# A change to a kernel

A Trainium2 kernel in Tile for eight cores. Each change is traced through the code before it is run; then its result is given, and at the end why.

## The inputs

From the reference program:

~~~python
kernel_name = 'mk_flamingo_gated_d1_seqx_r8_79acd5'
~~~

The reference program's inputs, by name, type and shape, before any split over the cores:

~~~text
x: bfloat16 [2, 512, 128]
ctx_1024: bfloat16 [2, 154, 128]
g_xattn: bfloat16 [1]
g_ffn: bfloat16 [1]
L0_xattn_Wq: bfloat16 [128, 128]
L0_xattn_Wk: bfloat16 [128, 128]
L0_xattn_Wv: bfloat16 [128, 128]
L0_xattn_Wo: bfloat16 [128, 128]
L0_ffn_Wr: bfloat16 [128, 8]
L0_ffn_W1: bfloat16 [8, 128, 512]
L0_ffn_b1: bfloat16 [8, 512]
L0_ffn_W2: bfloat16 [8, 512, 128]
L0_ffn_b2: bfloat16 [8, 128]
~~~

## The kernel

This version passes the check below.

~~~python
import numpy as np
import ml_dtypes
import concourse.bass as bass
import concourse.tile as tile
from concourse import mybir
from concourse.kernels.custom_comms.operand import DstId, remote_transfer
from concourse.libnrt import ArmIdentity, get_fabric
BF = mybir.dt.bfloat16
F32 = mybir.dt.float32
U32 = mybir.dt.uint32
U16 = mybir.dt.uint16
ACTF = mybir.ActivationFunctionType
ALU = mybir.AluOpType
AX = mybir.AxisListType
NEG = -1.0e30
BIG = 1.0e38
_ARMS = [ArmIdentity(k, n=128) for k in range(128)]
_PA = {a.logical: a.pa for a in _ARMS}
GROUPS = [list(range(8))]
def input_shard_spec():
    return {
        "x": ("core_a", ("core_b", "hbm"), None),
        "ctx_1024": ("core_a", None, None),
    }
def _pa(logical):
    return _PA[logical]
def _mask(src, dst):
    return get_fabric().get_dma_mask(src.rid, int(src.se_id), dst.rid, int(dst.se_id))
def _key_order():
    return np.array([2 * p + s for s in range(2) for p in range(77)])
def _token_order():
    return np.array([8 * p + t for t in range(8) for p in range(16)])
def _static_table():
    t = np.zeros((128, 525), np.float32)
    eye = np.eye(128, dtype=np.float32)
    t[:, 0:128] = -eye
    t[:, 128:256] = eye
    t[:, 256:384] = eye - 1.0 / 128.0
    tok = _token_order()
    t[:, 384:512] = tok[:, None] <= tok[None, :]
    for j in range(4):
        t[26 * j:26 * j + 26, 512 + j] = 1.0
    t[:, 516:524] = np.arange(8, dtype=np.float32)[None, :]
    root = np.sqrt(128.0 * 1e-5)
    t[:, 524] = root
    for row in (0, 1):
        col = t[:, 524].astype(ml_dtypes.bfloat16).astype(np.float64)
        t[:, 524] = col
        t[row, 524] += 128.0 * (root - col.mean())
    return t.astype(ml_dtypes.bfloat16)
def _core_table():
    order = _key_order()
    out = np.zeros((8, 128, 538), np.float32)
    for core in range(8):
        q = 128 * (core % 4) + np.arange(128)
        ok = order[None, :] <= q[:, None]
        m = np.where(ok, 0.0, NEG)
        out[core, :, 0:154] = m
        out[core, :, 154:282] = m[:, :128].T
        out[core, :, 282:410] = np.where(ok, BIG, 0.0)[:, :128].T
        out[core, 0:8, 410:538] = (np.arange(8) < core)[:, None]
    return out.astype(ml_dtypes.bfloat16)
def kernel(tc, ins, outs):
    nc = tc.nc
    out = outs[0]
    ET = mybir.EngineType
    stat_d = nc.inline_tensor(_static_table(), name="stat_tab")
    core_d = nc.inline_tensor(_core_table(), name="core_tab")
    with tc.sbuf_pool(name="sb", bufs=1) as sb, tc.psum_pool(name="ps", bufs=1) as ps:
        cnts = sb.tile([128, 16], BF, name="cnts")
        every = sb.tile([128, 8, 128], BF, name="every")
        nc.gpsimd.memset(every[:], 0.0)
        with tc.manual_schedule(engines={ET.PE, ET.DVE, ET.Activation, ET.SP, ET.Pool}):
            _body(tc, ins, out, sb, ps, stat_d, core_d, cnts, every)
def _body(tc, ins, out, sb, ps, stat_d, core_d, cnts, every):
    nc = tc.nc
    pe, dve, act, pool = nc.tensor, nc.vector, nc.scalar, nc.gpsimd
    x_in = ins["x"]
    ctx_in = ins["ctx_1024"]
    Wq, Wk, Wv, Wo = (ins["L0_xattn_" + n] for n in ("Wq", "Wk", "Wv", "Wo"))
    Wr, W1, b1, W2, b2 = (ins["L0_ffn_" + n] for n in ("Wr", "W1", "b1", "W2", "b2"))
    def sbt(shape, dt, name):
        return sb.tile(shape, dt, name=name)
    home = dict(ctxT_p=0, wkT_p=1, xcT_p=2, wqT_p=3, xT_p=7, rb1_p=5, kT_p=0, qr_p=1, s_p0=2, s_p1=3, s_p2=4,
                wvT_p=1, mix=1, t_p0=6, t_p1=5, t_p2=7, t_p3=6, t_p4=5, t_p5=0, t_p6=2, wo2_p=3,
                oA_p=7, oB_p=4, oT_p=6, xr_p=5, cnt_p=0, x1c_p=0, warm=7)
    for e, b in ((0, 2), (2, 3), (3, 7), (4, 4), (5, 6), (6, 1), (1, 5), (7, 0)):
        home["h_p%d" % e] = b
    def pst(shape, name, dt=F32, bank=None):
        bank = home[name] if bank is None else bank
        return ps.tile(shape, dt, name=name, tag="bank%d" % bank)
    def by_half(t):
        return t[:].rearrange("c (t p) -> c p t", p=16)
    def in_order(t):
        return t[:].rearrange("c (p t) -> c p t", p=16)
    x_sb = sbt([128, 128], BF, "x_sb")
    ctx_sb = sbt([77, 2, 128], BF, "ctx_sb")
    wq_sb = sbt([128, 128], BF, "wq_sb")
    wk_sb = sbt([128, 128], BF, "wk_sb")
    wv_sb = sbt([128, 128], BF, "wv_sb")
    wo_sb = sbt([128, 128], BF, "wo_sb")
    wr_sb = sbt([128, 8], BF, "wr_sb")
    w1_sb = sbt([128, 8, 512], BF, "w1_sb")
    w2_sb = sbt([128, 8, 4, 128], BF, "w2_sb")
    b1_sb = sbt([128, 8, 4], BF, "b1_sb")
    b2_sb = sbt([128, 128], BF, "b2_sb")
    g_sb = sbt([128, 2], BF, "g_sb")
    stat = sbt([128, 525], BF, "stat")
    core = sbt([128, 538], BF, "core")
    negI = stat[:, 0:128]
    eyecen = stat[:, 128:384]
    cen = stat[:, 256:384]
    triu = stat[:, 384:512]
    jmask = stat[0:104, 512:516]
    iota8 = stat[:, 516:524]
    epscol = stat[:, 524:525]
    maskq = core[:, 0:154]
    maskqr = core[:, 128:154]
    maskm = core[:, 154:282]
    maskmin = core[:, 282:410]
    gate = core[:, 410:538]
    act.preload_act_table(ACTF.Exp)
    pool.dma_start(out=ctx_sb[:], in_=ctx_in[0].rearrange("(p s) c -> p s c", s=2))
    nc.sync.dma_start(out=x_sb[:], in_=x_in[0])
    nc.sync.dma_start(out=wk_sb[:], in_=Wk[:, :])
    pid = act.partition_id()
    act.dma_start(out=core[:], in_=core_d[bass.ds(pid, 1), :, :].rearrange("a p f -> (a p) f"))
    nc.sync.dma_start(out=wq_sb[:], in_=Wq[:, :])
    nc.sync.dma_start(out=wv_sb[:], in_=Wv[:, :])
    nc.sync.dma_start(out=stat[:], in_=stat_d[:, :])
    nc.sync.dma_start(out=wo_sb[:], in_=Wo[:, :])
    nc.sync.dma_start(out=wr_sb[:], in_=Wr[:, :])
    nc.sync.dma_start(out=g_sb[:, 0:1], in_=ins["g_xattn"][0:1].unsqueeze(0).to_broadcast([128, 1]))
    nc.sync.dma_start(out=g_sb[:, 1:2], in_=ins["g_ffn"][0:1].unsqueeze(0).to_broadcast([128, 1]))
    nc.sync.dma_start(out=w1_sb[:], in_=W1.rearrange("e d f -> d e f"))
    nc.sync.dma_start(out=b1_sb[:], in_=b1.rearrange("e (p c) -> p e c", c=4))
    zero = sbt([128, 512], BF, "zero")
    dve.memset(zero[:].bitcast(F32), 0.0)
    st1 = sbt([128, 9], F32, "st1")
    dve.memset(st1[:, 6:8], 0.0)
    dve.memset(st1[:, 8:9], 128.0 * 1e-5)
    ident = sbt([128, 128], BF, "ident")
    pool.affine_select(out=ident[:], in_=zero[:, 0:128], compare_op=ALU.not_equal, fill=1.0, base=0,
                       pattern=[[-1, 128]], channel_multiplier=1)
    mhalf = sbt([128, 1], F32, "mhalf")
    pool.memset(mhalf[:], -0.5)
    hm0 = sbt([128, 16], F32, "hm0")
    pool.memset(hm0[:], 1.0)
    hm1 = sbt([128, 16], F32, "hm1")
    pool.affine_select(out=hm1[:], in_=hm0[:], compare_op=ALU.is_ge, fill=0.0, base=0,
                       pattern=[[-8, 16]], channel_multiplier=1)
    hm = sbt([128, 16], F32, "hm")
    pool.affine_select(out=hm[:], in_=hm1[:], compare_op=ALU.is_ge, fill=0.0, base=7,
                       pattern=[[8, 16]], channel_multiplier=-1)
    hd = sbt([128, 8], F32, "hd")
    pool.tensor_tensor(out=hd[:, 0:2], in0=hm[:, 8:10], in1=hm[:, 0:2], op=ALU.subtract)
    pool.tensor_copy(hd[:, 2:3], hm[:, 10:11])
    pool.tensor_tensor(out=hd[:, 3:8], in0=hm[:, 11:16], in1=hm[:, 2:7], op=ALU.subtract)
    krem = sbt([128, 4, 128], BF, "krem")
    pool.memset(krem[:, :, 104:128], 0.0)
    mxr = sbt([128, 4, 128], BF, "mxr")
    pool.memset(mxr[:, :, 104:128], 0.0)
    ones = sbt([128, 128], BF, "ones")
    dve.memset(ones[:], 1.0)
    inv = sbt([128, 128], BF, "inv")
    dve.memset(inv[:], 1.0 / 128.0)
    vaug = sbt([128, 16, 9], BF, "vaug")
    dve.memset(vaug[:, :, 8:9], 1.0)
    vrem = sbt([104, 16, 9], BF, "vrem")
    dve.memset(cnts[:], 0.0)
    qhi = sbt([128, 128], BF, "qhi")
    dve.memset(qhi[0:64, :], 0.0)
    wtb = sbt([128, 128], BF, "wtb")
    dve.memset(wtb[:], 0.0)
    dve.memset(b2_sb[:], 0.0)
    nc.sync.dma_start(out=b2_sb[0:16, :], in_=b2[:, :].unsqueeze(0).to_broadcast([2, 8, 128]))
    nc.sync.dma_start(out=w2_sb[:], in_=W2.rearrange("e (p c) d -> p e c d", c=4))
    warm = pst([128, 512], "warm")
    def fill(n, cols=512):
        for _ in range(n):
            pe.matmul(warm[:, 0:cols], zero[:, 0:128], zero[:, 0:cols], start=True, stop=True)
    s2 = pst([128, 3, 154], "s_p2")
    pe.matmul(s2[:], zero[:, 0:128], zero[:, 0:462].rearrange("p (h k) -> p h k", h=3), start=True, stop=False,
              skip_group_check=True)
    fill(3)
    fill(1, 256)
    fill(1, 64)
    dve.bn_stats(st1[:, 0:6], x_sb[:])
    mv1 = sbt([128, 2], F32, "mv1")
    dve.bn_aggr(mv1[:], st1[:])
    rstd1 = sbt([128, 1], BF, "rstd1")
    pool.tensor_tensor(out=rstd1[:], in0=mv1[:, 1:2], in1=mhalf[:], op=ALU.pow)
    xcen = sbt([128, 128], BF, "xcen")
    dve.tensor_scalar(out=xcen[:], in0=x_sb[:], scalar1=mv1[:, 0:1], scalar2=None, op0=ALU.subtract)
    wkT_p = pst([128, 128], "wkT_p", BF)
    pe.transpose(wkT_p[:], wk_sb[:], ident[:])
    wkT = sbt([128, 128], BF, "wkT")
    act.copy(wkT[:], wkT_p[:])
    ctxT_p = pst([128, 2, 78], "ctxT_p", BF)
    for s in range(2):
        pe.transpose(ctxT_p[:, s, 0:77], ctx_sb[:, s, :], ident[0:77, 0:77])
    ctxT = sbt([128, 154], BF, "ctxT")
    act.copy(ctxT[:].rearrange("p (s k) -> p s k", s=2), ctxT_p[:, :, 0:77])
    fill(1, 64)
    wqT_p = pst([128, 128], "wqT_p", BF)
    pe.transpose(wqT_p[:], wq_sb[:], ident[:])
    wqT = sbt([128, 128], BF, "wqT")
    act.copy(wqT[:], wqT_p[:])
    xcT_p = pst([128, 128], "xcT_p", BF)
    pe.transpose(xcT_p[:], xcen[:], ident[:])
    xcT = sbt([128, 128], BF, "xcT")
    dve.tensor_copy(xcT[:], xcT_p[:])
    rb1_p = pst([128, 128], "rb1_p")
    pe.matmul(rb1_p[:], rstd1[:].to_broadcast([128, 128]), ident[:], start=True, stop=True)
    rb1s = sbt([128, 128], F32, "rb1s")
    dve.tensor_copy(rb1s[:], rb1_p[:])
    kT_p = pst([128, 154], "kT_p")
    pe.matmul(kT_p[:], wkT[:], ctxT[:], start=True, stop=True)
    kT = sbt([128, 154], BF, "kT")
    act.copy(kT[:], kT_p[:])
    xT_p = pst([128, 128], "xT_p", BF)
    pe.transpose(xT_p[:], x_sb[:], ident[:])
    xT = sbt([128, 128], BF, "xT")
    dve.tensor_copy(by_half(xT), in_order(xT_p))
    hp = sbt([128, 8, 2], BF, "hp")
    pool.tensor_copy(hp[:], hm[:, 0:8].unsqueeze(2).to_broadcast([128, 8, 2]))
    ctxr = sbt([128, 4, 26], BF, "ctxr")
    pool.tensor_copy(ctxr[:], ctxT[:, 128:154].unsqueeze(1).to_broadcast([128, 4, 26]))
    jm = sbt([104, 16], F32, "jm")
    pool.affine_select(out=jm[:].rearrange("p (r j) -> p r j", r=4), in_=hm0[0:104, :].rearrange("p (r j) -> p r j", r=4),
                       compare_op=ALU.is_ge, fill=0.0, base=0, pattern=[[0, 4], [-26, 4]], channel_multiplier=1)
    pool.affine_select(out=vrem[:, :, 8:9].rearrange("p (r j) d -> p r (j d)", r=4),
                       in_=jm[:].rearrange("p (r j) -> p r j", r=4),
                       compare_op=ALU.is_ge, fill=0.0, base=25, pattern=[[0, 4], [26, 4]], channel_multiplier=-1)
    qr_p = pst([128, 128], "qr_p")
    pe.matmul(qr_p[:], wqT[:], xcT[:], start=True, stop=True)
    qT = sbt([128, 128], BF, "qT")
    seen = sbt([1, 10], F32, "seen")
    dve.tensor_tensor(out=qT[:], in0=qr_p[:], in1=rb1s[:], op=ALU.mult)
    kblk = sbt([128, 16, 154], BF, "kblk")
    def hcol(h):
        return hm[:, h:h + 1] if h < 8 else hd[:, h - 8:h - 7]
    def kheads(h, n):
        dve.tensor_tensor(
            out=kblk[:, h:h + n, :].rearrange("p h (a b) -> p h a b", b=2),
            in0=kT[:].rearrange("p (a b) -> p a b", b=2).unsqueeze(1).to_broadcast([128, n, 77, 2]),
            in1=hp[:, h:h + n, :].unsqueeze(2).to_broadcast([128, n, 77, 2]), op=ALU.mult)
    def kheada(h):
        act.activation(kblk[:, h, :], kT_p[:], ACTF.Copy, scale=hcol(h))
    kheads(1, 1)
    kheads(2, 3)
    kheads(5, 3)
    kheada(0)
    act.copy(s2[:], maskq.unsqueeze(1).to_broadcast([128, 3, 154]))
    kheada(8)
    kheada(9)
    kheada(10)
    def kheadp(h):
        pool.tensor_tensor(out=kblk[:, h, :], in0=kT[:], in1=hcol(h).to_broadcast([128, 154]), op=ALU.mult)
    for h in (12, 13, 14):
        kheadp(h)
    def kremc(r, n):
        pool.tensor_copy(krem[:, r:r + n, 0:104].rearrange("p r (j k) -> p r j k", j=4),
                         kblk[:, 4 * r:4 * r + 4 * n, 128:154].rearrange("p (r j) k -> p r j k", r=n))
    HEADS = ((0, 1), (2, 3, 4), (5, 6, 7), (8, 9, 10), (11, 12, 13), (14, 15), ())
    REST = ((2, 3), (3, 3), (6, 0), (6, 1))
    mx = sbt([128, 16], BF, "mx")
    scale = float(1.0 / np.sqrt(8.0))
    pm = sbt([128, 7, 4, 128], BF, "pm")
    s_ps, t_ps = {}, {}
    def smask(g, lo=0, n=3):
        if lo == 0:
            s_ps[g] = s_ps[g + 3] = pst([128, 3, 154], "s_p%d" % g)
        pe.matmul(s_ps[g][:, lo:lo + n, :], ident[:], maskq.unsqueeze(1).to_broadcast([128, n, 154]), start=(lo == 0),
                  stop=False, skip_group_check=True)
    def score(g, parts):
        h0, n = HEADS[g][0], len(HEADS[g])
        s_p = s_ps[g]
        lo = 0
        for m in parts:
            pe.matmul(s_p[:, lo:lo + m, :], qT[:], kblk[:, h0 + lo:h0 + lo + m, :], start=False, stop=(lo + m == n),
                      skip_group_check=True)
            lo += m
    def rowmax(g):
        h0, n = HEADS[g][0], len(HEADS[g])
        dve.tensor_reduce(out=mx[:, h0:h0 + n], in_=s_ps[g][:, 0:n, :], op=ALU.max, axis=AX.X)
    def mexp(eng, r, n=1):
        eng.tensor_tensor(
            out=mxr[:, r:r + n, 0:104].rearrange("p r (j k) -> p r j k", j=4),
            in0=mx[:, 4 * r:4 * r + 4 * n].rearrange("p (r j) -> p r j", r=n).unsqueeze(3).to_broadcast([128, n, 4, 26]),
            in1=maskqr.unsqueeze(1).unsqueeze(1).to_broadcast([128, n, 4, 26]), op=ALU.subtract)
    def tmask(g):
        t_ps[g] = pst([128, 4, 128], "t_p%d" % g)
        n = len(HEADS[g])
        pe.matmul(t_ps[g][:, 0:n, :], ident[:], maskm.unsqueeze(1).to_broadcast([128, n, 128]), start=True,
                  stop=False, skip_group_check=True)
    def tpre(g):
        masked = g in t_ps
        t_p = t_ps[g] if masked else pst([128, 4, 128], "t_p%d" % g)
        t_ps[g] = t_p
        q = qT if g < 3 else qhi
        for j, h in enumerate(HEADS[g]):
            pe.matmul(t_p[:, j, :], kblk[:, h, 0:128], q[:], start=(j == 0 and not masked), stop=False,
                      skip_group_check=True)
        for r, (b, j) in enumerate(REST):
            if b == g:
                pe.matmul(t_p[:, j, :], krem[:, r, :], qT[:] if r < 2 else qhi[:], start=(j == 0), stop=False,
                          skip_group_check=True)
    def tfin(g):
        t_p = t_ps[g]
        used = [mx[:, h:h + 1].to_broadcast([128, 128]) for h in HEADS[g]]
        used += [mxr[:, r, :] for r, (b, j) in enumerate(REST) if b == g]
        n = len(used)
        for j, m in enumerate(used):
            pe.matmul(t_p[:, j, :], m, negI, start=False, stop=(j == n - 1), skip_group_check=True)
        act.activation(pm[:, g, 0:n, :], t_p[:, 0:n, :], ACTF.Exp, scale=scale)
    def tmin(eng, g):
        n = len(HEADS[g])
        v = pm[:, g, 0:n, :].bitcast(U16)
        eng.tensor_tensor(out=v, in0=v, in1=maskmin.bitcast(U16).unsqueeze(1).to_broadcast([128, n, 128]), op=ALU.min)
    smask(0)
    smask(1, 0, 2)
    score(0, (1, 1))
    rowmax(0)
    smask(1, 2, 1)
    score(1, (1, 1, 1))
    rowmax(1)
    s_ps[2] = s_ps[5] = s2
    score(2, (3,))
    rowmax(2)
    kremc(0, 2)
    kheadp(11)
    mexp(pool, 0)
    kheadp(15)
    wvT_p = pst([128, 128], "wvT_p", BF)
    pe.transpose(wvT_p[:], wv_sb[:], ident[:])
    wvT = sbt([128, 128], BF, "wvT")
    act.copy(wvT[:], wvT_p[:])
    act.copy(qhi[64:128, :], qT[64:128, :])
    tmask(0)
    tpre(0)
    tfin(0)
    mix = pst([128, 280], "mix")
    v_p, vr_p, wrm_p = mix[:, 0:128], mix[0:104, 128:256], mix[:, 256:280]
    tpre(1)
    score(3, (3,))
    rowmax(3)
    tfin(1)
    wr_p = pst([128, 8], "wr_p", bank=0)
    pe.matmul(wr_p[:], cen, wr_sb[:], start=True, stop=True)
    wrf = sbt([128, 8], F32, "wrf")
    wrh = sbt([128, 16], BF, "wrh")
    act.copy(wrf[:], wr_p[:])
    act.copy(wrh[:, 0:8], wr_p[:])
    tpre(2)
    score(4, (3,))
    rowmax(4)
    mexp(pool, 1)
    kremc(2, 2)
    tg = sbt([128, 2], F32, "tg")
    act.activation(tg[:], g_sb[:], ACTF.Tanh)
    tfin(2)
    score(5, (2,))
    rowmax(5)
    tmin(pool, 1)
    tpre(3)
    tfin(3)
    pe.matmul(v_p, ctxT[:, 0:128], wvT[:], start=True, stop=True, skip_group_check=True)
    pe.matmul(vr_p, ctxr[:].rearrange("p j k -> p (j k)"), wvT[:], start=True, stop=True, skip_group_check=True)
    tpre(4)
    tfin(4)
    tmask(5)
    tpre(5)
    dve.tensor_copy(vaug[:, :, 0:8], v_p.rearrange("p (h d) -> p h d", h=16))
    mexp(dve, 2, 2)
    dve.tensor_tensor(out=vrem[:, :, 0:8].rearrange("p (r j) d -> p r j d", r=4),
                      in0=vr_p.rearrange("p (r j d) -> p r j d", r=4, j=4),
                      in1=jmask.unsqueeze(1).unsqueeze(3).to_broadcast([104, 4, 4, 8]), op=ALU.mult)
    tfin(5)
    tpre(6)
    tfin(6)
    wo2_p = pst([128, 256], "wo2_p")
    wo2 = sbt([128, 256], BF, "wo2")
    mf = sbt([128, 8], F32, "mf")
    tmin(pool, 2)
    pool.tensor_tensor(out=wrh[:, 8:16], in0=wrf[:], in1=wrh[:, 0:8], op=ALU.subtract)
    tmin(dve, 3)
    with tc.collective(replica_groups=GROUPS, shared_outs=[cnts[0:8, :], every[:]], sems=2) as cc:
        rc, rf = cc.sems
        slot = {h: (g, j) for g, hs in enumerate(HEADS) for j, h in enumerate(hs)}
        oA_p = pst([128, 8, 9], "oA_p")
        oB_p = pst([128, 8, 9], "oB_p")
        oT_p = pst([128, 128], "oT_p", BF)
        rs = sbt([128, 16], F32, "rs")
        o_n = sbt([128, 128], BF, "o_n")
        def weighted(o_p, base, lo, hi, order):
            for i, h in enumerate(order):
                g, j = slot[h]
                pe.matmul(o_p[:, h - base, :], pm[:, g, j, :], vaug[:, h, :], start=(i == 0), stop=False,
                          skip_group_check=True)
            for r in range(lo // 4, hi // 4):
                pe.matmul(o_p[:, 4 * r - base:4 * r - base + 4, :], pm[0:104, REST[r][0], REST[r][1], :], vrem[:, 4 * r:4 * r + 4, :],
                          start=False, stop=(r == hi // 4 - 1), skip_group_check=True)
        def recip(o_p, lo, hi):
            dve.reciprocal(rs[:, lo:hi].unsqueeze(2), o_p[:, :, 8:9])
        def norm(o_p, lo, hi):
            dve.tensor_tensor(
                out=o_n[:, 8 * lo:8 * hi].rearrange("p (h d) -> p h d", d=8), in0=o_p[:, :, 0:8],
                in1=rs[:, lo:hi].unsqueeze(2).to_broadcast([128, hi - lo, 8]), op=ALU.mult)
        xr_p = pst([128, 384], "xr_p")
        x1_p = xr_p[:, 256:384]
        xl_p = xr_p[:, 0:128]
        rb2_p = xr_p[:, 128:256]
        lg_p = wrm_p[:, 16:24]
        h_tiles, y_tiles = {}, {}
        def hstart(e):
            h_p = h_tiles[e] = pst([128, 4, 128], "h_p%d" % e)
            pe.matmul(h_p[:], ident[:], b1_sb[:, e, :].unsqueeze(2).to_broadcast([128, 4, 128]), start=True, stop=False)
        def ytile(es, bank):
            y_p = pst([128, len(es), 128], "y_p%d" % es[0], bank=bank)
            for i, e in enumerate(es):
                y_tiles[e] = y_p[:, i, :]
        weighted(oA_p, 0, 0, 8, range(8))
        tmin(dve, 4)
        recip(oA_p, 0, 8)
        pe.matmul(wo2_p[:], wo_sb[:], eyecen, start=True, stop=True)
        pe.matmul(wrm_p[:, 8:16], wo_sb[:], wrh[:, 0:8], start=True, stop=False, skip_group_check=True)
        pe.matmul(wrm_p[:, 8:16], wo_sb[:], wrh[:, 8:16], start=False, stop=True, skip_group_check=True)
        dve.tensor_scalar(out=mf[:], in0=wrm_p[:, 8:16], scalar1=tg[:, 0:1], scalar2=None, op0=ALU.mult)
        act.preload_act_table(ACTF.Gelu)
        norm(oA_p, 0, 8)
        weighted(oB_p, 8, 8, 16, (8, 9, 10, 14, 15, 11, 12, 13))
        mh = sbt([128, 16], BF, "mh")
        pool.tensor_copy(mh[:, 0:8], mf[:])
        pool.tensor_tensor(out=mh[:, 8:16], in0=mf[:], in1=mh[:, 0:8], op=ALU.subtract)
        pe.matmul(xl_p, cen, xT[:], start=True, stop=False, skip_group_check=True)
        recip(oB_p, 8, 16)
        norm(oB_p, 8, 16)
        dve.tensor_scalar(out=wo2[:], in0=wo2_p[:], scalar1=tg[:, 0:1], scalar2=None, op0=ALU.mult)
        x1c_p = pst([128, 129], "x1c_p")
        pe.matmul(x1c_p[:, 0:128], xT[:], cen, start=True, stop=False, skip_group_check=True)
        pe.matmul(x1c_p[:, 128:129], inv[:], epscol, start=False, stop=False, skip_group_check=True)
        hstart(0)
        hstart(3)
        pe.transpose(oT_p[:], o_n[:], ident[:])
        oT = sbt([128, 128], BF, "oT")
        dve.tensor_copy(by_half(oT), in_order(oT_p))
        pe.matmul(lg_p, xT[:], wrh[:, 0:8], start=True, stop=False, skip_group_check=True)
        pe.matmul(lg_p, xT[:], wrh[:, 8:16], start=False, stop=False, skip_group_check=True)
        pe.matmul(x1_p, xT[:], ident[:], start=False, stop=False, skip_group_check=True)
        hstart(4)
        pe.matmul(x1c_p[:, 0:128], oT[:], wo2[:, 128:256], start=False, stop=True, skip_group_check=True)
        pe.matmul(lg_p, oT[:], mh[:, 0:8], start=False, stop=False, skip_group_check=True)
        pe.matmul(lg_p, oT[:], mh[:, 8:16], start=False, stop=True, skip_group_check=True)
        pe.matmul(xl_p, wo2[:, 128:256], oT[:], start=False, stop=False, skip_group_check=True)
        pe.matmul(x1_p, oT[:], wo2[:, 0:128], start=False, stop=True, skip_group_check=True)
        sq = sbt([128, 129], F32, "sq")
        var2 = sbt([128, 1], F32, "var2")
        act.activation(sq[:], x1c_p[:], ACTF.Square, scale=float(1.0 / np.sqrt(128.0)), accum_out=var2[:])
        rstd2 = sbt([128, 1], BF, "rstd2")
        pool.tensor_tensor(out=rstd2[:], in0=var2[:], in1=mhalf[:], op=ALU.pow)
        top = sbt([128, 8], F32, "top")
        dve.max(top[:], lg_p)
        idx = sbt([128, 8], U32, "idx")
        dve.max_index(idx[:], top[:], lg_p)
        oh = sbt([128, 2, 8], BF, "oh")
        dve.tensor_tensor(
            out=oh[:], in0=iota8.unsqueeze(1).to_broadcast([128, 2, 8]),
            in1=idx[:, 0:2].unsqueeze(2).to_broadcast([128, 2, 8]), op=ALU.is_equal)
        ohf = oh[:].rearrange("p k e -> p (k e)")
        xl = sbt([128, 128], F32, "xl")
        act.copy(xl[:], xl_p)
        x1 = sbt([128, 128], F32, "x1")
        act.copy(x1[:], x1_p)
        hstart(2)
        hstart(5)
        cnt_p = pst([128, 16], "cnt_p")
        pe.matmul(cnt_p[:], ones[:], ohf, start=True, stop=True)
        hstart(6)
        cnt = sbt([1, 16], BF, "cnt")
        act.copy(cnt[:], cnt_p[0:1, :])
        gap = sbt([128, 1], F32, "gap")
        dve.tensor_tensor(out=gap[:], in0=top[:, 0:1], in1=top[:, 1:2], op=ALU.subtract)
        pe.matmul(rb2_p, rstd2[:].to_broadcast([128, 128]), ident[:], start=True, stop=True, skip_group_check=True)
        hstart(7)
        gap2 = sbt([128, 1], F32, "gap2")
        dve.scalar_tensor_tensor(out=gap2[:], in0=gap[:], scalar=0.5, in1=rstd2[:], op0=ALU.mult, op1=ALU.mult)
        th = sbt([128, 1], F32, "th")
        act.activation(th[:], gap2[:], ACTF.Tanh)
        x2T = sbt([128, 128], BF, "x2T")
        dve.tensor_tensor(out=x2T[:], in0=rb2_p, in1=xl[:], op=ALU.mult)
        hT = sbt([128, 8, 4, 128], BF, "hT")
        def hmain(e):
            if e == 1:
                h_tiles[e] = pst([128, 4, 128], "h_p%d" % e)
            h_p = h_tiles[e]
            for c in range(4):
                pe.matmul(h_p[:, c, :], w1_sb[:, e, c:512:4], x2T[:], start=(e == 1), stop=(e == 1 or c == 3))
        def gelu(e):
            act.activation(hT[:, e], h_tiles[e][:] if e != 1 else hb[:], ACTF.Gelu)
        def ymain(e):
            for c in range(4):
                pe.matmul(y_tiles[e], hT[:, e, c, :], w2_sb[:, e, c, :], start=(c == 0), stop=(c == 3),
                          skip_group_check=True)
        hmain(0)
        gelu(0)
        hmain(1)
        tv = sbt([128, 2], F32, "tv")
        dve.tensor_scalar(out=tv[:, 0:1], in0=th[:], scalar1=0.5, scalar2=0.5, op0=ALU.mult, op1=ALU.add)
        dve.tensor_scalar(out=tv[:, 1:2], in0=th[:], scalar1=-0.5, scalar2=0.5, op0=ALU.mult, op1=ALU.add)
        ohw = sbt([128, 2, 8], F32, "ohw")
        dve.scalar_tensor_tensor(
            out=ohw[:], in0=oh[:], scalar=tg[:, 1:2],
            in1=tv[:].unsqueeze(2).to_broadcast([128, 2, 8]), op0=ALU.mult, op1=ALU.mult)
        hb = sbt([128, 4, 128], F32, "hb")
        dve.tensor_tensor(out=hb[:], in0=h_tiles[1][:], in1=b1_sb[:, 1, :].unsqueeze(2).to_broadcast([128, 4, 128]),
                          op=ALU.add)
        inc = cc.remote_dma_broadcast_einops(cnts[0:8, :], cnt[:], remote_sem=rc, repeat="R p f -> S (R p) f")
        cc.wait_inc(rc, inc, acquire=[cnts[0:8, :]])
        hmain(2)
        gelu(2)
        gelu(1)
        hmain(3)
        gelu(3)
        wk2 = sbt([128, 2, 8], F32, "wk2")
        rk_p = pst([128, 16], "rk_p", bank=2)
        pe.matmul(rk_p[:], triu, ohf, start=True, stop=False, skip_group_check=True)
        pe.matmul(rk_p[:], gate, cnts[:], start=False, stop=True, skip_group_check=True)
        for t in (wtb[:, 0:16], wk2[:]):
            dve.scalar_tensor_tensor(
                out=t if len(t.shape) == 3 else t.rearrange("p (k e) -> p k e", k=2),
                in0=rk_p[:].rearrange("p (k e) -> p k e", k=2), scalar=160.0, in1=ohw[:], op0=ALU.is_le, op1=ALU.mult)
        wt = sbt([128, 8], F32, "wt")
        dve.tensor_tensor(out=wt[:], in0=wk2[:, 0, :], in1=wk2[:, 1, :], op=ALU.add)
        hmain(4)
        gelu(4)
        ytile((0, 1), 5)
        def ypart(e, cs):
            for c in cs:
                pe.matmul(y_tiles[e], hT[:, e, c, :], w2_sb[:, e, c, :], start=(c == 0), stop=(c == 3),
                          skip_group_check=True)
        def comb(e, acc):
            dve.tensor_copy(seen[:, e:e + 1], y_tiles[e][0:1, 0:1])
            nxt = sbt([128, 128], F32 if e < 7 else BF, "acc%d" % e)
            dve.scalar_tensor_tensor(out=nxt[:], in0=y_tiles[e], scalar=wt[:, e:e + 1], in1=acc, op0=ALU.mult,
                                     op1=ALU.add)
            return nxt[:]
        ypart(0, (0, 1))
        wtT_p = pst([128, 128], "wtT_p", BF, bank=2)
        pe.transpose(wtT_p[:], wtb[:], ident[:])
        wtT = sbt([128, 128], BF, "wtT")
        dve.tensor_copy(wtT[:], wtT_p[:])
        ypart(0, (2, 3))
        sc = comb(0, x1[:])
        ytile((2,), 3)
        ymain(2)
        sc = comb(2, sc)
        wb_p = pst([128, 128], "wb_p", bank=2)
        pe.matmul(wb_p[:], wtT[:], b2_sb[:], start=True, stop=True, skip_group_check=True)
        hmain(5)
        gelu(5)
        dve.tensor_copy(seen[:, 8:9], wb_p[0:1, 0:1])
        base = sbt([128, 128], F32, "base")
        dve.tensor_tensor(out=base[:], in0=wb_p[:], in1=sc, op=ALU.add)
        ymain(1)
        sc = comb(1, base[:])
        hmain(6)
        gelu(6)
        ytile((3,), 7)
        ymain(3)
        sc = comb(3, sc)
        ytile((4,), 4)
        ymain(4)
        sc = comb(4, sc)
        hmain(7)
        gelu(7)
        for e, b in ((5, 3), (6, 5), (7, 2)):
            ytile((e,), b)
            ymain(e)
            sc = comb(e, sc)
        for arm in tc.SwitchCoreId([mybir.EngineType.Pool], n=128):
            rank = arm.logical % 8
            home = _pa(arm.logical - rank)
            engines = _mask(arm.pa, home)
            bits = [b for b in range(16) if engines >> b & 1]
            per = len(bits) // 8
            cc.remote_dma_fused([
                remote_transfer(
                    dst_ids=[DstId(rid=home.rid, pnc=home.pnc)],
                    dma_engine_mask=sum(1 << b for b in bits[t::8]),
                    remote_sem=rf.sem, src=sc[16 * t:16 * t + 16, :],
                    dst=every[16 * rank:16 * rank + 16, t, :])
                for t in range(8)])
            if rank == 0:
                total = sum(bin(_mask(_pa(arm.logical + r), home)).count("1") for r in range(8))
                cc.wait_inc(rf, total, acquire=[every[:]])
    flat = out[:, :, :].flatten().rearrange("(p f) -> p f", p=128)
    nc.sync.dma_start(out=flat, in_=every[:].rearrange("p t f -> p (t f)"))
~~~

## The check

Each version is built for the chip and then run in the instruction-level simulator with its race detector on. The run must end, and the outputs must be finite and agree with the reference within bounds. A version can fail by a data race, a semaphore race, a deadlock, NaN or inf, wrong values, a read of memory that it has not written, or a refusal by the build. The simulator fills memory that was never written with NaN and refuses most reads of bytes that still belong to an earlier tile. Tile gives a tile its slot at its first write; tiles of one tag take their slots in the order in which the code first writes them, while other ready work may be reordered; a deadlock over slots is found when the kernel is built. The race detector takes semaphore waits and drains, with what follows from them, as order. Queue order serves between TensorE's matmuls and transposes, except in the row-tile case below; on another engine it does not order a compute instruction's write after an earlier compute instruction's read, whatever the distance. It also counts as data races, when nothing orders them, two engines on one PSUM bank and 32-partition quadrant, reads included; two matmuls from different row tiles of one tiling mode into one bank and quadrant; and two Pool instructions in which different Q7 cores both read or both write the same 16 partitions, the cores being counted from each operand's start partition. A wait on an engine's compute instruction covers its earlier compute instructions. Most reads of SBUF or PSUM bytes last written under another tensor's name are refused, padding included.

## Change 1, to the kernel above

~~~diff
--- before.py
+++ after.py
@@ -69,7 +69,6 @@
     with tc.sbuf_pool(name="sb", bufs=1) as sb, tc.psum_pool(name="ps", bufs=1) as ps:
         cnts = sb.tile([128, 16], BF, name="cnts")
         every = sb.tile([128, 8, 128], BF, name="every")
-        nc.gpsimd.memset(every[:], 0.0)
         with tc.manual_schedule(engines={ET.PE, ET.DVE, ET.Activation, ET.SP, ET.Pool}):
             _body(tc, ins, out, sb, ps, stat_d, core_d, cnts, every)
 def _body(tc, ins, out, sb, ps, stat_d, core_d, cnts, every):
@@ -385,8 +384,8 @@
     tmin(pool, 2)
     pool.tensor_tensor(out=wrh[:, 8:16], in0=wrf[:], in1=wrh[:, 0:8], op=ALU.subtract)
     tmin(dve, 3)
-    with tc.collective(replica_groups=GROUPS, shared_outs=[cnts[0:8, :], every[:]], sems=2) as cc:
-        rc, rf = cc.sems
+    with tc.collective(replica_groups=GROUPS, shared_outs=[cnts[0:8, :], every[:]], sems=3) as cc:
+        rc, rf = cc.sems[0], cc.sems[1:]
         slot = {h: (g, j) for g, hs in enumerate(HEADS) for j, h in enumerate(hs)}
         oA_p = pst([128, 8, 9], "oA_p")
         oB_p = pst([128, 8, 9], "oB_p")
@@ -433,6 +432,7 @@
         mh = sbt([128, 16], BF, "mh")
         pool.tensor_copy(mh[:, 0:8], mf[:])
         pool.tensor_tensor(out=mh[:, 8:16], in0=mf[:], in1=mh[:, 0:8], op=ALU.subtract)
+        pool.memset(every[:], 0.0)
         pe.matmul(xl_p, cen, xT[:], start=True, stop=False, skip_group_check=True)
         recip(oB_p, 8, 16)
         norm(oB_p, 8, 16)
@@ -588,11 +588,13 @@
                 remote_transfer(
                     dst_ids=[DstId(rid=home.rid, pnc=home.pnc)],
                     dma_engine_mask=sum(1 << b for b in bits[t::8]),
-                    remote_sem=rf.sem, src=sc[16 * t:16 * t + 16, :],
+                    remote_sem=rf[rank // 4].sem, src=sc[16 * t:16 * t + 16, :],
                     dst=every[16 * rank:16 * rank + 16, t, :])
                 for t in range(8)])
             if rank == 0:
-                total = sum(bin(_mask(_pa(arm.logical + r), home)).count("1") for r in range(8))
-                cc.wait_inc(rf, total, acquire=[every[:]])
-    flat = out[:, :, :].flatten().rearrange("(p f) -> p f", p=128)
-    nc.sync.dma_start(out=flat, in_=every[:].rearrange("p t f -> p (t f)"))
+                for b in range(2):
+                    total = sum(_mask(_pa(arm.logical + r), home).bit_count() for r in range(4 * b, 4 * b + 4))
+                    cc.wait_inc(rf[b], total, acquire=[every[64 * b:64 * b + 64]])
+    for b in range(2):
+        nc.sync.dma_start(out=out[b].flatten().rearrange("(p f) -> p f", p=64),
+                          in_=every[64 * b:64 * b + 64].rearrange("p t f -> p (t f)"))
~~~

### Trace

1. The diff, hunk by hunk.
 - Hunk 1 drops `nc.gpsimd.memset(every[:], 0.0)`, which stood before the manual schedule.
 - Hunk 2 sets `sems=3`; `rc` is the first semaphore and `rf` a list of two.
 - Hunk 3 adds `pool.memset(every[:], 0.0)` inside the collective, between the Pool instructions for `mh` and the one for `rstd2`.
 - Hunk 4 gives ranks 0-3 the semaphore `rf[0]` and ranks 4-7 `rf[1]`. It makes two waits on rank 0, each acquiring 64 partitions of `every`, and splits the output DMA in two.

2. Does the semaphore split count correctly? Each rank issues 8 transfers, with `per` unused and the masks `bits[t::8]` partitioning `bits`. The increments from rank r therefore total the popcount of its mask, the same sum as before, now grouped. For b=0, r runs over 0..3 and the senders use `rf[rank // 4]` = `rf[0]`. For b=1, r runs over 4..7 and they use `rf[1]`. Rank 3 gives 3//4 = 0 and rank 4 gives 1. The sums match their senders, and no semaphore is fed by the other group. `bit_count()` on the mask equals `bin(...).count("1")`. `rf[i].sem` has the form that `rf.sem` had.

3. Do the acquired partitions match? Rank r writes `every[16 * rank:16 * rank + 16, t, :]`. Ranks 0..3 cover partitions 0..63, which is `every[0:64]`; ranks 4..7 cover 64..127, which is `every[64:128]`. Rank 3 ends at 64 and rank 4 starts there. Each acquire names exactly the bytes that its own semaphore counts.

4. Are the two output DMAs right? The old map was partition p to flat elements 1024p..1024p+1023. With `out[b]` of 512*128 = 65536 elements, `p=64` gives f = 1024, and the b=1 half starts at flat 65536 = 64*1024. The mapping is identical if the first dimension of `out` is 2. `q = 128 * (core % 4)` with eight cores indicates two batches of 512 tokens. Each source is `[64, 1024]`, contiguous within a partition, SBUF to DRAM on SP, which is legal.

5. Who writes `every` before the output reads it on cores 1..7? Only the new memset does, since every destination is `home`, rank 0. The memset covers `[128, 8, 128]` whole, and Tile's RAW edge makes the SP DMAs wait for it. No unwritten byte is read there. On rank 0 the eight senders cover all 128 partitions and all eight t.

6. Is the new memset legal, and how does it sit beside its Pool neighbours? It is a bf16 SBUF write on Pool from partition 0, with no PSUM operand. Before it come two `mh` instructions and after it `rstd2`; all start at partition 0, so each Q7 core keeps to its own 16 partitions and no core overlap arises. `rstd2` is delayed by at most the memset's length, and no new wait cycle appears, because the memset waits for nothing later.

7. The remaining question is what orders rank 0's memset against the peers' writes into rank 0's `every`. Before the change the memset preceded `tc.collective(... shared_outs=[cnts[0:8, :], every[:]] ...)`, so whatever readiness the entry announces to peers came after it. Now the buffer is handed over at the entry and locally written afterwards. The body of `tc.collective` is not printed, so where the ready signals are issued is not visible. Readiness attached to the entry does not follow the memset.

8. Could the count exchange supply the order instead? Take rank 5 as sender. Its transfer reads `sc`, which descends from `wt`, from `rk_p`, from `cnts`, and so from `cc.wait_inc(rc, inc, ...)`. That wait needs rank 0's broadcast to have landed. So the send is after rank 0's broadcast of `cnt`. The question becomes whether rank 0's broadcast is after rank 0's memset.

9. Trace that broadcast's data. `cnt` is `act.copy(cnt[:], cnt_p[0:1, :])`. `cnt_p` is the PE matmul of `ones` and `ohf`. `ohf` is DVE's, from `idx`, from `lg_p`. `lg_p` uses `mh`, whose two Pool instructions stand just before the memset. A wait on them covers what is earlier on Pool, and the memset is later.

10. Does another wait on Pool after the memset come in before `cnt`? The next Pool result is `rstd2`. Its readers are `pe.matmul(rb2_p, ...)` and DVE's `gap2`, both written after `cnt_p` and after `act.copy(cnt[:], ...)`. ACT before that copy runs `sq`, `xl` and `x1`, none of which reads `rstd2`. PE runs `hstart(2)`, `hstart(5)` and the `cnt_p` matmul, and none of these needs it. The chain through ACT's copy therefore misses the memset.

11. Does the Pool queue itself close it, if the broadcast is issued from Pool? The issuing engine of `remote_dma_broadcast_einops` is not printed. Pool order would put memset, `rstd2` and broadcast in sequence, but the Trainium skill's GPSIMD page states that consecutive Pool instructions are no barrier between Q7 cores: a core may start the next while others still write. The check likewise takes waits and drains as order. The broadcast reads `cnt`, not `every`, so nothing obliges it to wait for the memset.

12. Does a local dependency on `every` in the final send help? At most it makes rank 5 wait for rank 5's own memset. The bytes at stake are rank 0's, and rank 5's local memset says nothing of them. Rank 0's own send is ordered locally; the other seven are not.

13. Would the values come out wrong? In time the memset finishes long before the experts' work, so the data would likely survive. The fault is the missing order: a Pool write and remote DMA writes to the same `every` bytes on core 0.

14. Weighing. The semaphore counts, slices, output map and zero fill all hold. The open place is the memset after the buffer is shared: no printed wait puts it before the peers' writes. A late ready signal or an unseen wait could still save it, and a builder check against such a write is a lesser possibility. The forecast is a data race on `every` at rank 0.

Verdict before the run: it fails with a data race (chance of passing: 40 in 100).

### Result

The version failed with a data race.

~~~text
concourse.bass_interp.WorkerRaceCondition: Worker process crashed during simulation: 1 (exit code 1)
Worker 1 raised bass_rust.RaceCondition: Multi-core race on every_101: prior op issued by core 0, current op issued by core 4 (detected on core 0)
WRITE(every_101) without proper synchronization with prior op WRITE(every_101) which is core 0 Pool instruction #36, but this WRITE is only synchronized with core 0 Pool instructions through #35.
Prior Instruction I-393 :  PL Memset wait:S[DMAHOSTGEN0_88]>=16 out=[dt.bfloat16@every_101_set:[[1024, 128], [1, 1024]]] mode=Const constant=0  update:S[Pool_88]++1 layer=timed_kernel
Current Instruction I-588 :  PL RemoteDMAHostgenTriggerAnt wait:S[monotonic_255]>=R[Pool_monotonic_255_cnt] out=[dt.bfloat16@every_101_set+65536:[[1024, 16], [1, 128]], dt.bfloat16@every_101_set+65664:[[1024, 16], [1, 128]], dt.bfloat16@every_101_set+65792:[[1024, 16], [1, 128]], dt.bfloat16@every_101_set+65920:[[1024, 16], [1, 128]], dt.bfloat16@every_101_set+66048:[[1024, 16], [1, 128]], dt.bfloat16@every_101_set+66176:[[1024, 16], [1, 128]], dt.bfloat16@every_101_set+66304:[[1024, 16], [1, 128]], dt.bfloat16@every_101_set+66432:[[1024, 16], [1, 128]]] in=[dt.bfloat16@acc7_583_set:[[128, 16] [cut]
Prior In
~~~

## Trying a fix

Step 9 found this fault, after step 7's entry. Prior `I-393`, Pool #36, is core 0's moved memset; #35 is likely the second `mh` write. Current `I-588` is core 4's send into partitions 64-79. Writing before the entry puts zeros ahead of both the hand-over and `mh`.

~~~diff
--- before.py
+++ after.py
@@ -384,4 +384,5 @@
     tmin(pool, 2)
     pool.tensor_tensor(out=wrh[:, 8:16], in0=wrf[:], in1=wrh[:, 0:8], op=ALU.subtract)
+    pool.memset(every[:], 0.0)
     tmin(dve, 3)
     with tc.collective(replica_groups=GROUPS, shared_outs=[cnts[0:8, :], every[:]], sems=3) as cc:
@@ -433,5 +434,4 @@
         pool.tensor_copy(mh[:, 0:8], mf[:])
         pool.tensor_tensor(out=mh[:, 8:16], in0=mf[:], in1=mh[:, 0:8], op=ALU.subtract)
-        pool.memset(every[:], 0.0)
         pe.matmul(xl_p, cen, xT[:], start=True, stop=False, skip_group_check=True)
         recip(oB_p, 8, 16)
~~~

The waits on `mh` now cover the memset, so the chain through `lg_p`, `cnt` and the count broadcast carries it to every sender; the entry follows it too. No tile is added and the memset keeps whole-tile coverage. The remaining risk is a second fault in the split semaphores or acquired halves that the first race hid. Their sums and slices agree, so a pass is likely. Chance of passing: 90 in 100.

The patched version was refused by the build.

~~~text
(TensorTensor: I-310)Source Kernel "test_kernel:timed_kernel"File "kernel.py",line 319 [ERROR] [NCC_EBIR039] Integer operation min with dtype uint16 not supported on Pool engine - This operation/dtype combination is not supported on Pool engine. Bitwise ops (and, or, xor, not) are only supported on DVE for 32-bit integers. abs_value_int is a unary op and not valid for TensorTensor.
~~~

### A second try, on top of the first

The run shows no race, but a refusal does not itself prove the first fault gone; it gives no sign that the memset's move was wrong. The refused operation is a `TensorTensor` with `min` on `uint16` on Pool, `I-310`. The only such form is in `tmin`, which bitcasts `pm` and `maskmin` to `U16` and takes `ALU.min`; line 319 is likely its `eng.tensor_tensor`. Two calls pass Pool, `tmin(pool, 1)` and `tmin(pool, 2)`; which one `I-310` is cannot be read from the message. Neither change 1 nor the first patch wrote them, so why the starting version was accepted stays open. A repair has to keep this operation off Pool. Groups 3 and 4 already run it on DVE in the same form, so both Pool calls go there.

~~~diff
--- before.py
+++ after.py
@@ -362,5 +362,5 @@
     score(5, (2,))
     rowmax(5)
-    tmin(pool, 1)
+    tmin(dve, 1)
     tpre(3)
     tfin(3)
@@ -382,5 +382,5 @@
     wo2 = sbt([128, 256], BF, "wo2")
     mf = sbt([128, 8], F32, "mf")
-    tmin(pool, 2)
+    tmin(dve, 2)
     pool.tensor_tensor(out=wrh[:, 8:16], in0=wrf[:], in1=wrh[:, 0:8], op=ALU.subtract)
     pool.memset(every[:], 0.0)
~~~

No `uint16` minimum is left on Pool, and the DVE form has the operands of groups 3 and 4. Each moved call waits only for its earlier `tfin`, which needs nothing later from DVE, so no cycle arises, and Tile renews the waits of the readers of `pm`. The memset still precedes `mh` and the entry. A refusal of another line, or a race in the split semaphores not yet shown, remains possible. Chance of passing: 85 in 100.

The patched version passed the check.

The run confirms the two patches together; the first alone was refused by the build. No race on `every` shows, but the patched version was not run on a chip. The fault is cured. Given up are the memset's place inside the collective and Pool's share of the minima. "waits only for its earlier `tfin`" is false: `tmin` also reads `maskmin`, loaded into `core` by DMA. Between the entry and `mh`'s first write would likely serve too.

## Why change 1 failed

Rule, from the message and the stated check: a remote write needs an order, made by waits or drains and what follows from them, after the owner's earlier write of the same bytes. Before the change, the memset preceded the collective's entry, and nothing local wrote zeros after the hand-over. After it, the count exchange carried a wait on `mh`, written just before the memset, and the message reports core 4's send as ordered only after Pool #35.

The refusal gives another rule, as its message puts it: a `TensorTensor` `min` with `uint16` is not supported on Pool. That is separate from the race, and the runs leave open why the starting version was accepted.

On a chip only the checker objects: core 4 sends after all eight experts, long after the short memset would have ended (not run).

The trace in hindsight. The forecast was right. Steps 9 and 10 decided it, and they hold. Steps 1 and 8 take `cc.wait_inc` for a wait, though it only declares the count; the `rk_p` read of `cnts` carries the wait, so step 8's conclusion stands. Step 6 left out that the Memset itself waits, for `S[DMAHOSTGEN0_88]>=16` in the message, so its "at most the memset's length" is unsupported. Step 7 rested on the unprinted entry of `tc.collective`, step 11 on an unprinted issuing engine; the message settles that neither ordered the memset. Step 13's guess about values was not run. The trace did not look at `tmin` on Pool, which the change left alone and which the build refused after the first patch. The patched version keeps the split semaphores, the two acquires and the two output DMAs, and it passed.

To carry over. When a fill of a shared buffer moves from before a collective's entry to inside it, follow the data path to each peer's send and check that it carries a wait on the fill or on a later compute instruction of the fill's engine, or follows an explicit drain of that engine after the fill, not merely a wait on the instruction before it.
